# A change to a kernel

A Trainium2 kernel in raw Bass for eight cores. Each change is traced through the code before it is run; then its result is given, and at the end why.

## The inputs

From the reference program:

~~~python
kernel_name = 'mk_seq_postln_d1_jaxref_r8_9bd5e5'
_drawn_inputs = setup_inputs
def setup_inputs(seed: int=0):
    np.random.seed(seed)
    _w = jnp.asarray
    def _L0_attn_setup():
        import jax, jax.numpy as jnp
        import numpy as np
        B, S, E, H = (2, 256, 128, 16)
        D = E // H
        key = jax.random.key(seed)
        k1, k2, k3 = jax.random.split(key, 3)
        x = jax.random.normal(k1, (B, S, E), dtype=jnp.float32)
        lim_qkv = np.sqrt(6.0 / (E + 3 * E)).astype(np.float32)
        lim_out = np.sqrt(6.0 / (E + E)).astype(np.float32)
        w_qkv = jax.random.uniform(k2, (E, 3 * E), jnp.float32, -lim_qkv, lim_qkv)
        w_out = jax.random.uniform(k3, (E, E), jnp.float32, -lim_out, lim_out)
        return {'x': x, 'w_qkv': w_qkv, 'w_out': w_out}
    _L0_attn_in = _L0_attn_setup()
    def _L0_ffn_setup():
        import jax, jax.numpy as jnp
        import numpy as np
        E, H, I, K = (8, 128, 256, 2)
        B, S = (4, 256)
        key = jax.random.key(seed)
        k1, k2, k3, k4 = jax.random.split(key, 4)
        x = jax.random.normal(k1, (B, S, H), dtype=jnp.float32)
        router_w = jax.random.uniform(k2, (E, H), dtype=jnp.float32, minval=-1.0, maxval=1.0) / np.sqrt(H).astype(np.float32)
        w13 = jax.random.normal(k3, (E, H, 2 * I), dtype=jnp.float32) * 0.02
        w2 = jax.random.normal(k4, (E, I, H), dtype=jnp.float32) * 0.02
        return {'x': x, 'router_w': router_w, 'w13': w13, 'w2': w2}
    _L0_ffn_in = _L0_ffn_setup()
    _d = {'L0_attn_x': _L0_attn_in['x'], 'L0_attn_w_qkv': _L0_attn_in['w_qkv'], 'L0_attn_w_out': _L0_attn_in['w_out'], 'L0_ffn_router_w': _L0_ffn_in['router_w'], 'L0_ffn_w13': _L0_ffn_in['w13'], 'L0_ffn_w2': _L0_ffn_in['w2']}
    _x0 = _d['L0_attn_x']
    _d['L0_attn_x'] = jax.random.normal(jax.random.fold_in(jax.random.key(seed), 1), (4, 1024, 128), dtype=_x0.dtype)
    del _x0
    return _d
def setup_inputs(seed=0):
    import zlib
    import numpy as np
    out = dict(_drawn_inputs(seed))
    spreads = {}
    factors = {'L0_ffn_router_w': 8.0, 'L0_ffn_w13': 8.0, 'L0_ffn_w2': 8.0}
    for name, (base, spread) in spreads.items():
        noise = np.random.default_rng([zlib.crc32(name.encode()), seed]).standard_normal(out[name].shape)
        drawn = base * np.exp(spread * noise) if base else spread * noise
        out[name] = jnp.asarray(drawn.astype(out[name].dtype))
    for name, factor in factors.items():
        out[name] = (out[name] * factor).astype(out[name].dtype)
    return out
~~~

## The kernel

This version passes the check below. Parts that the changes do not touch are left out, as marked.

~~~python
from contextlib import ExitStack
import concourse.bass as bass
from concourse import mybir
F32 = mybir.dt.float32
BF16 = mybir.dt.bfloat16
F32R = mybir.dt.float32r
U32 = mybir.dt.uint32
ALU = mybir.AluOpType
ACT = mybir.ActivationFunctionType
AX_X = mybir.AxisListType.X
CORES = 8
P = 128
B, S, E = 4, 1024, 128
H, D = 16, 8
OWN = B * S // CORES
BANK = 512
GROUPS = 2
G = OWN // GROUPS
GT = G // P
KEY_TILES = S // P
PAIRS = H // 2
PGS = GROUPS * PAIRS
QH = 4
QUADS = GROUPS * H // QH
KT = 2
PER_PAIR = KEY_TILES // KT
PER_QUAD = 2 * PER_PAIR
ENTRIES = PGS * PER_PAIR
SCALE = float(D) ** -0.5
EPS = 1e-5
PARTS = 2
Q_PART = [0, 0, 1]
K_PART = [0, 1, 0]
TERMS = len(Q_PART)
STRIDE = TERMS + 1
SLOT = STRIDE * D
SLOTS = P // SLOT
DEPTH = H // SLOTS
SIGNS = 4
ROW_GROUPS = [(1, 2), (2, 4)]
AHEAD = 8
TURN_AFTER = 0
IDLE_STEP = 6
IDLE_FROM = 0
LATE_AT = [1, 2, 3, 5, 6]
TURN_OUT = 5
IDLE_COLS = 256
UNITS = 2 * GT
LAG = 2
PBUF = 4
VCOLS = 32
NX, NI = 8, 256
FIRST_SHARES = 2
TAKEN = 2
BLOCKS = NI // P
STEPS = GROUPS * NX
DLAG = 4
HBUF = 6
SILUS = 4
SLAG = 2
NORMS = 2 * GROUPS * GT
MINUS_ONES = -1.0058441162109375
def slot_of(pair):
    return (0, 2, 2, 0)[pair % 4], pair // 2
# ... lines 65 to 82 left out
LATE = [("q", 0), ("k", 0), ("k", 1), ("v", 0), ("v", 1)]
LATE_PARTS = 3
# ... lines 85 to 92 left out
FILLS = fill_order()
FILL_OF = {fill: i for i, fill in enumerate(FILLS)}
BUFFERS = 3
def buffer_of(kind, n):
    return (FILL_OF[kind, n] + BUFFERS - 1) % BUFFERS
def fill_before(kind, n):
    i = FILL_OF[kind, n] - BUFFERS
    return FILLS[i] if i >= 0 else None
def turn_step(pg):
    return (pg + 1) * UNITS - AHEAD + TURN_AFTER
def pair_turned_at(n):
    return [pg for pg in range(PGS) if turn_step(pg) == n]
def need(engine, semaphore, count):
    if count > 0:
        engine.wait_ge(semaphore, count)
def post_ln_block(nc, head_rows, xT, xres, w_qkv, w_out, router_t, w13, w2, out):
    share_scratch = nc.dram_tensor("share_scratch", (GROUPS, NX * GT, P), F32).ap()
    with ExitStack() as ctx:
        def sb(name, shape, dt=F32):
            return ctx.enter_context(nc.sbuf_tensor(name, shape, dt))
        def bank(name, columns=BANK):
            return ctx.enter_context(nc.psum_tensor(name, [P, columns], F32))
        def sem(name):
            return ctx.enter_context(nc.semaphore(name))
        ident = sb("ident", [P, P])
        ident_r = sb("ident_r", [P, P], F32R)
        minus_half = sb("minus_half", [P, NORMS])
        expert = sb("expert", [P, NX])
# ... lines 121 to 129 left out
        w2_sb = sb("w2_sb", [P, NX, BLOCKS, E])
# ... lines 131 to 134 left out
        QX = sb("QX", [P, DEPTH, OWN], F32R)
        KX = sb("KX", [P, DEPTH, S], F32R)
        VX = sb("VX", [P, KEY_TILES, H, VCOLS])
# ... lines 138 to 146 left out
        res_sb = sb("res_sb", [P, GT, E])
        stats = sb("stats", [P, NORMS, 6])
        moment = sb("moment", [P, NORMS, 2])
        var = sb("var", [P, 2, NORMS])
        x1_sb = sb("x1_sb", [P, GT, E])
        x1T_sb = sb("x1T_sb", [P, G])
        x1T_hi = sb("x1T_hi", [P, GROUPS, G], F32R)
        x1T_lo = sb("x1T_lo", [P, GROUPS, G], F32R)
# ... lines 155 to 157 left out
        taken = sb("taken", [P, GT, TAKEN, NX])
        prob = sb("prob", [P, GT, NX])
        weight = sb("weight", [P, 3, GT])
        taken_weight = sb("taken_weight", [P, GT, TAKEN])
        shares = sb("shares", [P, P // GT, GT])
        shares_sb = sb("shares_sb", [NX * GT, P])
        share_in = sb("share_in", [P, GROUPS, NX, G])
        out_sb = sb("out_sb", [P, GROUPS, GT, E])
        early = ExitStack()
        xT_sb = early.enter_context(nc.sbuf_tensor("xT_sb", [P, S], F32))
        q_parts = early.enter_context(nc.sbuf_tensor("q_parts", [P, PARTS, OWN], F32R))
        k_parts = early.enter_context(nc.sbuf_tensor("k_parts", [P, PARTS, S], F32R))
        early.close()
        silu_sb = sb("silu_sb", [P, SILUS, BLOCKS, G])
        hT = sb("hT", [P, HBUF, BLOCKS, G])
        yT_sb = sb("yT_sb", [P, G])
        wide = [bank(f"wide{i}", 2 * BANK) for i in range(BUFFERS)]
        psO = bank("psO")
        psM = bank("psM")
        psB = [wide[buffer_of("scores", ENTRIES - BUFFERS + i)] for i in range(BUFFERS)]
        psY = [psO[:, g * G:(g + 1) * G] for g in range(GROUPS)]
        y_turned_in = [[psM[:, t * P:(t + 1) * P] for t in range(GT)], [psB[(STEPS - 3 + t) % BUFFERS][:, 0:P] for t in range(GT)]]
        qk_in, v_in, signs_in = sem("qk_in"), sem("v_in"), sem("signs_in")
        weights_cleared, rows_spread = sem("weights_cleared"), sem("rows_spread")
        x_in = [sem(f"x_in{i}") for i in range(2)]
# ... lines 183 to 186 left out
        constants_ready, vx_ready = sem("constants_ready"), sem("vx_ready")
# ... lines 188 to 197 left out
        out_copied, out_turned, normalized = sem("out_copied"), sem("out_turned"), sem("normalized")
        att_turned, attT_ready, proj_ready = sem("att_turned"), sem("attT_ready"), sem("proj_ready")
        residual_ready, var_ready, root_ready = sem("residual_ready"), sem("var_ready"), sem("root_ready")
        x1_ready, x1_turned = sem("x1_ready"), sem("x1_turned")
        x1T_ready, x1T_high, x1T_split = sem("x1T_ready"), sem("x1T_high"), sem("x1T_split")
        logits_ready, shifted_ready, ranked_ready, router_exp = sem("logits_ready"), sem("shifted_ready"), sem("ranked_ready"), sem("router_exp")
        gates_ready, shares_turned = sem("gates_ready"), sem("shares_turned")
        shares_copied, shares_stored = sem("shares_copied"), sem("shares_stored")
        shares_in = [[sem(f"shares_in{g}_{piece}") for piece in range(2)] for g in range(GROUPS)]
        dve_step = sem("dve_step")
        gate_ready, up_ready, silu_done, up_used = sem("gate_ready"), sem("up_ready"), sem("silu_done"), sem("up_used")
        h_done = sem("h_done")
        y_ready, y_copied, y_turned = sem("y_ready"), sem("y_copied"), sem("y_turned")
        out_ready, out_stored = sem("out_ready"), sem("out_stored")
        FIRST = [(QX[:, 0, :], psO[:, :], 0, 0), (KX[:, 0, 0:BANK], psM[:, :], 1, 0), (KX[:, 0, BANK:S], wide[1][:, 0:BANK], 1, 1)]
        def late_bank(j):
            return (psO, psM, psO, psO, psM)[j]
        def parts_of(i, part):
            kind, half = LATE[i]
            return q_parts[:, part, :] if kind == "q" else k_parts[:, part, half * BANK:(half + 1) * BANK]
        def signs(kind):
            first = 0 if kind == "q" else 2
            return signs_sb[:, first:first + 1], signs_sb[:, first + 1:first + 2]
# ... lines 221 to 230 left out
        def lay_q(engine, i, t):
            lay_rows(engine, i, t, QX, q_parts, Q_PART[t], 1, q_rows_in)
        def lay_k(engine, i, t):
            lay_rows(engine, i, t, KX, k_parts, K_PART[t], LATE_PARTS, k_rows_in)
        Q_TERMS = list(range(TERMS))
        K_TERMS = sorted(range(TERMS), key=lambda t: K_PART[t])
        block = ctx.enter_context(nc.Block())
        @block.sync
        def _(sp):
            sp.dma_start(xT_sb[:, 0:BANK], xT[:, 0:BANK]).then_inc(x_in[0], 16)
            sp.wait_ge(qk_in, 16)
            sp.wait_ge(x_in[0], 16)
            sp.dma_start(xT_sb[:, BANK:S], xT[:, BANK:S]).then_inc(x_in[1], 16)
            sp.dma_start(w_v_sb[:, :], w_qkv[:, 2 * E:3 * E]).then_inc(v_in, 16)
            def load_expert(e):
                sp.dma_start(w13_in[:, e % WBUF, :], w13[e]).then_inc(experts_in[e], 16)
                sp.dma_start(w2_sb[:, e, :, :], w2[e].rearrange("(k p) h -> p k h", p=P)).then_inc(experts_in[e], 16)
            for e in range(2):
                load_expert(e)
            def load_shift(pg):
                g, pair = divmod(pg, PAIRS)
                slot, at = slot_of(pair)
                sp.wait_ge(shift_copied, pg + 1)
                row = slot * SLOT + TERMS
                first = QX[row:row + 1, at:at + 1, g * G:(g + 1) * G].bitcast(F32)
                sp.dma_start(bass.AP(first.tensor, first.offset, [[SLOT * DEPTH * OWN, 2], [P, GT], [1, P]]),
                             shift_sb[:, :].bitcast(F32)).then_inc(shift_in, 16)
            def spread_shares(g):
                sp.wait_ge(shares_copied, g + 1)
                sp.dma_start(share_scratch[g], shares_sb[:, :]).then_inc(shares_stored, 16)
                sp.wait_ge(shares_stored, (g + 1) * 16)
                for piece, (first, last) in enumerate(((0, FIRST_SHARES), (FIRST_SHARES, NX))):
                    row = share_scratch[g:g + 1, first * GT:last * GT, :].rearrange("o r p -> o (r p)")
                    sp.dma_start(share_in[:, g, first:last, :].rearrange("p e t -> p (e t)"),
                                 row.to_broadcast([P, (last - first) * G])).then_inc(shares_in[g][piece], 16)
            sp.wait_ge(kx_cleared, 1)
            sp.wait_ge(q_cleared, 1)
            for t in Q_TERMS:
                lay_q(sp, 0, t)
            for pg in range(PGS):
                load_shift(pg)
                if pg == 0:
                    for t in K_TERMS:
                        if K_PART[t] == 1:
                            lay_k(sp, 0, t)
                    for t in Q_TERMS:
                        lay_q(sp, 1, t)
                if pg == 1:
                    for t in K_TERMS:
                        lay_k(sp, 1, t)
                if pg == 2:
                    for e in range(2, WBUF):
                        load_expert(e)
                if pg == 4:
                    sp.dma_start(wout_sb[:, :], w_out).then_inc(weights_in, 16)
                    sp.dma_start(router_sb[:, :], router_t).then_inc(weights_in, 16)
                    sp.dma_start(xres_sb[:, :, :, :], xres.rearrange("p (g t h) -> p g t h", g=GROUPS, t=GT)).then_inc(xres_in, 16)
                if 3 <= pg < 3 + NX - WBUF:
                    e = WBUF + pg - 3
                    sp.wait_ge(w_split, e - WBUF + 1)
                    load_expert(e)
            for g in range(GROUPS):
                spread_shares(g)
            for g in range(GROUPS):
                sp.wait_ge(out_ready, g + 1)
                sp.dma_start(out[:, g * GT * E:(g + 1) * GT * E].rearrange("p (t h) -> p t h", t=GT),
                             out_sb[:, g, :, :]).then_inc(out_stored, 16)
            sp.wait_ge(out_stored, GROUPS * 16)
        @block.gpsimd
        def _(pool):
            nc.gpsimd.memset(ident[:, :], 0.0).then_inc(ident_step, 1)
            pool.wait_ge(ident_step, 1)
            nc.gpsimd.affine_select(out=ident[:, :], in_=ident[:, :], compare_op=ALU.not_equal, fill=1.0, base=0,
                                    pattern=[[-1, P]], channel_multiplier=1).then_inc(ident_ready, 1)
            nc.gpsimd.memset(KX[:, 1:DEPTH, :].rearrange("p a t -> p (a t)").bitcast(F32), -1.0).then_inc(kx_cleared, 1)
            nc.gpsimd.memset(VX[:, :, :, :], 0.0).then_inc(ident_step, 1)
            pool.wait_ge(ident_step, 2)
            nc.gpsimd.memset(VX[:, :, :, D:D + 1], 1.0).then_inc(vx_ready, 1)
            nc.gpsimd.memset(minus_half[:, :], -0.5)
            for e in range(NX):
                nc.gpsimd.memset(expert[:, e:e + 1], float(e))
            nc.gpsimd.memset(shares[:, :, :], 0.0).then_inc(constants_ready, 1)
            def low_part(i):
                pool.wait_ge(part_high, i + 1)
                pool.wait_ge(late_read, i + 1)
                nc.gpsimd.tensor_tensor(parts_of(i, 1), late_x[:, i, :], parts_of(i, 0).bitcast(F32), ALU.subtract).then_inc(part_low, 1)
            def low_weights(e):
                pool.wait_ge(w_high, e + 1)
                nc.gpsimd.tensor_tensor(w13_lo[:, e, :], w13_in[:, e % WBUF, :], w13_hi[:, e, :].bitcast(F32), ALU.subtract).then_inc(w_split, 1)
            def root(n):
                pool.wait_ge(var_ready, n + 1)
                blocks = slice(n * GT, (n + 1) * GT)
                nc.gpsimd.tensor_tensor(var[:, 0, blocks], moment[:, blocks, 1], minus_half[:, blocks], ALU.pow).then_inc(root_ready, 1)
            def low_tokens(g):
                pool.wait_ge(x1T_high, g + 1)
                nc.gpsimd.tensor_tensor(x1T_lo[:, g, :], x1T_sb[:, :], x1T_hi[:, g, :].bitcast(F32), ALU.subtract).then_inc(x1T_split, 1)
            for i in range(LATE_PARTS):
                low_part(i)
            for e in range(NX):
                low_weights(e)
            root(0)
            low_tokens(0)
            root(1)
            low_tokens(1)
            root(2)
            root(3)
        @block.tensor
        def _(pe):
# ... lines 339 to 402 left out
            def take_misc(reader, count):
                if misc_reader:
                    pe.wait_ge(*misc_reader.pop())
                misc_reader.append((reader, count))
# ... lines 407 to 433 left out
            def turn_att(g):
                take_misc(attT_ready, g + 1)
                pe.wait_ge(normalized, (g + 1) * QUADS // GROUPS)
                for t in range(GT):
                    last = nc.tensor.transpose(psM[:, t * P:(t + 1) * P], att_sb[:, g, t, :], ident[:, :])
                last.then_inc(att_turned, 1)
# ... lines 440 to 446 left out
            def turn_x1(g):
                take_misc(x1T_ready, g + 1)
                pe.wait_ge(x1_ready, g + 1)
                for t in range(GT):
                    last = nc.tensor.transpose(psM[:, t * P:(t + 1) * P], x1_sb[:, t, :], ident[:, :])
                last.then_inc(x1_turned, 1)
            def route(g):
                take_misc(ranked_ready, g + 1)
                for t in range(GT):
                    last = nc.tensor.matmul(psM[:, t * NX:(t + 1) * NX], x1T_sb[:, t * P:(t + 1) * P], router_sb[:, :], start=True, stop=True)
                last.then_inc(logits_ready, 1)
            def turn_shares(g):
                take_misc(shares_copied, g + 1)
                pe.wait_ge(gates_ready, g + 1)
                nc.tensor.transpose(psM[:, 0:P], shares[:, :, :].rearrange("p e t -> p (e t)"), ident[:, :]).then_inc(shares_turned, 1)
            def turn_y():
                take_misc(out_ready, 1)
                pe.wait_ge(y_copied, 1)
                for t in range(GT):
                    nc.tensor.transpose(y_turned_in[0][t], yT_sb[:, t * P:(t + 1) * P], ident[:, :]).then_inc(y_turned, 1)
            def last_down():
                f = STEPS - 1
                pe.wait_ge(h_done, f + 1)
                pe.wait_ge(up_used, f)
                pe.wait_ge(out_copied, PGS)
                for t in range(GT):
                    for blk in range(BLOCKS):
                        nc.tensor.matmul(y_turned_in[1][t], hT[:, f % HBUF, blk, t * P:(t + 1) * P], w2_sb[:, f % NX, blk, :], start=(blk == 0), stop=False)
                pe.wait_ge(y_copied, 2)
                for t in range(GT):
                    nc.tensor.matmul(y_turned_in[1][t], yT_sb[:, t * P:(t + 1) * P], ident[:, :], start=False, stop=True).then_inc(y_turned, 1)
            def three_passes(target, high, low, high_t, low_t):
                nc.tensor.matmul(target, high, high_t, start=True, stop=False)
                nc.tensor.matmul(target, high, low_t, start=False, stop=False)
                return nc.tensor.matmul(target, low, high_t, start=False, stop=True)
            def gate_or_up(f, which):
                g, e = divmod(f, NX)
                tokens = x1T_hi[:, g, :], x1T_lo[:, g, :]
                for blk in range(BLOCKS):
                    cols = slice(which * NI + blk * P, which * NI + (blk + 1) * P)
                    at = which * BANK + blk * G
                    last = three_passes(psB[f % BUFFERS][:, at:at + G], w13_hi[:, e, cols], w13_lo[:, e, cols], *tokens)
                return last
            def gate(f):
                if f % NX == 0:
                    pe.wait_ge(x1T_split, f // NX + 1)
                if f == 0:
                    pe.wait_ge(w_split, NX)
                    pe.wait_ge(max_done, ENTRIES)
                    pe.wait_ge(ident_rounded, 1)
                if f < BUFFERS:
                    pe.wait_ge(exp_done, ENTRIES - BUFFERS + 1 + f)
                need(pe, silu_done, f - BUFFERS + 1)
                gate_or_up(f, 0).then_inc(gate_ready, 1)
            def up(f):
                need(pe, up_used, f - BUFFERS + 1)
                gate_or_up(f, 1).then_inc(up_ready, 1)
            def down(f):
                g, e = divmod(f, NX)
                y_bank = psY[g]
                if e == 0:
                    need(pe, y_copied, g)
                    nc.tensor.matmul(y_bank, ident_r[:, :], x1T_hi[:, g, :], start=True, stop=False)
                    nc.tensor.matmul(y_bank, ident_r[:, :], x1T_lo[:, g, :], start=False, stop=False)
                pe.wait_ge(h_done, f + 1)
                for blk in range(BLOCKS):
                    last = nc.tensor.matmul(y_bank, w2_sb[:, e, blk, :], hT[:, f % HBUF, blk, :], start=False,
                                            stop=(f in (NX - 1, STEPS - 2) and blk == BLOCKS - 1))
                last.then_inc(y_ready, 1)
            for n in range(-AHEAD, ENTRIES + LAG):
                if 0 <= n < ENTRIES:
                    score(n)
# ... lines 519 to 540 left out
                    turn_x1(0)
                if n == AT_ROUTE:
                    route(0)
                if n == AT_SHARES:
                    turn_shares(0)
                if n == ENTRIES - 1:
                    gate(0)
                if n == ENTRIES:
                    up(0)
            for f in range(1, STEPS + DLAG - 1):
                if f < STEPS:
                    gate(f)
                if f == 1:
# ... lines 554 to 563 left out
                    turn_att(1)
                if f >= DLAG:
                    down(f - DLAG)
                if f == NX - 1:
                    turn_shares(1)
                if f == NX + 5:
                    turn_y()
            last_down()
        @block.scalar
        def _(act):
            act.dma_start(w_qk_sb[:, :, :].rearrange("p k c -> p (k c)"), w_qkv[:, 0:2 * E]).then_inc(qk_in, 16)
# ... lines 575 to 579 left out
            for which in range(2):
                rows = w_rows_sb[:, which, :].rearrange("p (s r) -> p s r", r=STRIDE)
                nc.scalar.copy(rows[:, :, 0:TERMS], w_qk_sb[:, which, 0:SLOTS * D].unsqueeze(2)
                               .to_broadcast([P, SLOTS * D, TERMS])).then_inc(rows_spread, 1)
            def lift_first(i):
                if i == 0:
                    act.wait_ge(signs_in, 16)
                act.wait_ge(projected, i + 1)
                scale, bias = signs("q" if i == 0 else "k")
                nc.scalar.activation(lift[:, i, :], FIRST[i][1], ACT.Identity, scale=scale, bias=bias).then_inc(lifted, 1)
# ... lines 590 to 615 left out
            def copy_attT(g):
                act.wait_ge(att_turned, g + 1)
                need(act, proj_ready, g)
                nc.scalar.copy(attT_sb[:, :], psM[:, 0:G]).then_inc(attT_ready, 1)
            def copy_x1T(g):
                act.wait_ge(x1_turned, g + 1)
                need(act, logits_ready, g)
                need(act, x1T_split, g)
                nc.scalar.copy(x1T_sb[:, :], psM[:, 0:G]).then_inc(x1T_ready, 1)
                act.wait_ge(x1T_ready, g + 1)
                nc.scalar.copy(x1T_hi[:, g, :], x1T_sb[:, :]).then_inc(x1T_high, 1)
            def router_exps(g):
                act.wait_ge(shifted_ready, g + 1)
                nc.scalar.activation(prob[:, :, :], prob[:, :, :], ACT.Exp).then_inc(router_exp, 1)
            def copy_shares(g):
                act.wait_ge(shares_turned, g + 1)
                need(act, shares_stored, g * 16)
                nc.scalar.copy(shares_sb[:, :], psM[0:NX * GT, 0:P]).then_inc(shares_copied, 1)
            for i in range(len(FIRST)):
                lift_first(i)
            for n in range(-AHEAD, ENTRIES):
# ... lines 637 to 651 left out
                if n == 3:
                    act.wait_ge(ident_ready, 1)
                    nc.scalar.copy(ident_r[:, :], ident[:, :]).then_inc(ident_rounded, 1)
                if n == AT_TURN:
                    copy_attT(0)
# ... lines 657 to 659 left out
            copy_out(PGS - 1)
            def silu(f):
                act.wait_ge(gate_ready, f + 1)
                need(act, h_done, f - SILUS + 1)
                nc.scalar.activation(silu_sb[:, f % SILUS].rearrange("p b t -> p (b t)"), psB[f % BUFFERS][:, 0:BANK], ACT.Silu).then_inc(silu_done, 1)
            def copy_y(g):
                act.wait_ge(y_ready, (g + 1) * NX - g)
                need(act, y_turned, g * GT)
                nc.scalar.copy(yT_sb[:, :], psY[g]).then_inc(y_copied, 1)
            for f in range(STEPS):
                silu(f)
                if f == 1:
                    copy_attT(1)
                if f == 5:
                    copy_x1T(1)
                if f == NX - 1:
                    copy_shares(1)
                if f == 6:
                    router_exps(1)
                if f == NX + 3:
                    copy_y(0)
            copy_y(1)
        @block.vector
        def _(dve):
            nc.vector.memset(zero_sb[:, :], 0.0).then_inc(zero_ready, 1)
            nc.vector.memset(w_rows_sb[:, :, :], 0.0).then_inc(weights_cleared, 1)
            def lay_first(i):
                rows, source, _, _ = FIRST[i]
                dve.wait_ge(lifted, i + 1)
                nc.vector.tensor_tensor(rows, source, lift[:, i, :].bitcast(F32), ALU.add).then_inc(first_laid, 1)
            nc.vector.memset(QX[:, 1:DEPTH, :].rearrange("p a t -> p (a t)").bitcast(F32), 0.0).then_inc(q_cleared, 1)
            for i in range(2):
# ... lines 692 to 703 left out
            def step(instruction):
                instruction.then_inc(dve_step, 1)
                made[0] += 1
            def settle():
                dve.wait_ge(dve_step, made[0])
            def link(instruction):
                step(instruction)
                settle()
            def normalize(i):
                g, quad = divmod(i, QUADS // GROUPS)
                turned = psM[:, 0:G].rearrange("p (h t c) -> p h t c", t=GT, c=VCOLS)
                dve.wait_ge(out_turned, i + 1)
                link(nc.vector.reciprocal(inv_sum[:, :, :], turned[:, :, :, D]))
                heads = att_sb[:, g, :, quad * QH * D:(quad + 1) * QH * D].rearrange("p t (h d) -> p h t d", d=D)
                nc.vector.tensor_tensor(heads, turned[:, :, :, 0:D], inv_sum[:, :, :].unsqueeze(3).to_broadcast([P, QH, GT, D]),
                                        ALU.mult).then_inc(normalized, 1)
            def statistics(n, src, t):
                step(nc.vector.bn_stats(stats[:, n * GT + t, :], src))
            def moments(n):
                settle()
                for block in range(n * GT, (n + 1) * GT):
                    last = nc.vector.bn_aggr(moment[:, block, :], stats[:, block, :])
                step(last)
            def add_eps(n):
                settle()
                variances = moment[:, n * GT:(n + 1) * GT, 1]
                nc.vector.tensor_scalar(variances, variances, EPS, None, ALU.add).then_inc(var_ready, 1)
            def inverse_root(n):
                blocks = slice(n * GT, (n + 1) * GT)
                dve.wait_ge(root_ready, n + 1)
                inverse, factor = (var[:, m, blocks] for m in range(2))
                link(nc.vector.tensor_tensor(factor, inverse, inverse, ALU.mult))
                link(nc.vector.scalar_tensor_tensor(out=factor, in0=factor, scalar=-0.5, in1=moment[:, blocks, 1], op0=ALU.mult, op1=ALU.mult))
                link(nc.vector.scalar_tensor_tensor(out=inverse, in0=factor, scalar=1.5, in1=inverse, op0=ALU.add, op1=ALU.mult))
            def residual(g):
                dve.wait_ge(proj_ready, g + 1)
                if g == 0:
                    dve.wait_ge(xres_in, 16)
                nc.vector.tensor_tensor(res_sb[:, :, :], psM[:, 0:G].rearrange("p (t h) -> p t h", t=GT), xres_sb[:, g], ALU.add).then_inc(residual_ready, 1)
            def residual_statistics(g, t):
                dve.wait_ge(residual_ready, g + 1)
                statistics(g, res_sb[:, t, :], t)
            def norm1(g):
                need(dve, x1_turned, g)
                for t in range(GT):
                    n = g * GT + t
                    last = nc.vector.tensor_scalar(x1_sb[:, t, :], res_sb[:, t, :], moment[:, n, 0:1], var[:, 0, n:n + 1],
                                                   ALU.subtract, ALU.mult)
                last.then_inc(x1_ready, 1)
            def rank_logits(g):
                dve.wait_ge(logits_ready, g + 1)
                for t in range(GT):
                    last = nc.vector.max(ranked[:, t, :], psM[:, t * NX:(t + 1) * NX])
                link(last)
                nc.vector.tensor_tensor(prob[:, :, :], ranked[:, :, :], ranked[:, :, 0:1].to_broadcast([P, GT, NX]),
                                        ALU.subtract).then_inc(shifted_ready, 1)
                for t in range(GT):
                    last = nc.vector.max_index(ranked_at[:, t, :], ranked[:, t, :], psM[:, t * NX:(t + 1) * NX])
                last.then_inc(ranked_ready, 1)
            def keep_x1T():
                dve.wait_ge(x1_turned, 1)
                nc.vector.tensor_copy(x1T_sb[:, :], psM[:, 0:G]).then_inc(x1T_ready, 1)
                dve.wait_ge(x1T_ready, 1)
                nc.vector.tensor_copy(x1T_hi[:, 0, :], x1T_sb[:, :]).then_inc(x1T_high, 1)
            def keep_shares():
                dve.wait_ge(shares_turned, 1)
                nc.vector.tensor_copy(shares_sb[:, :], psM[0:NX * GT, 0:P]).then_inc(shares_copied, 1)
            def mark_taken(g):
                if g == 0:
                    dve.wait_ge(constants_ready, 1)
                dve.wait_ge(ranked_ready, g + 1)
                link(nc.vector.tensor_copy(taken_at[:, :, :], ranked_at[:, :, 0:TAKEN]))
                for t in range(GT):
                    last = nc.vector.tensor_tensor(taken[:, t], taken_at[:, t, :].unsqueeze(2).to_broadcast([P, TAKEN, NX]),
                                                   expert[:, :].unsqueeze(1).to_broadcast([P, TAKEN, NX]), ALU.is_equal)
                step(last)
            def share(g):
                dve.wait_ge(router_exp, g + 1)
                total, pair, inverse = (weight[:, k] for k in range(3))
                nc.vector.tensor_tensor(pair, prob[:, :, 0], prob[:, :, 1], ALU.add)
                link(nc.vector.tensor_reduce(total, prob[:, :, :], AX_X, ALU.add))
                link(nc.vector.scalar_tensor_tensor(out=pair, in0=total, scalar=1e-6, in1=pair, op0=ALU.mult, op1=ALU.add))
                link(nc.vector.reciprocal(inverse, pair))
                link(nc.vector.tensor_tensor(taken_weight[:, :, :], prob[:, :, 0:TAKEN], inverse.unsqueeze(2).to_broadcast([P, GT, TAKEN]), ALU.mult))
                for t in range(GT):
                    last = nc.vector.tensor_tensor(taken[:, t], taken[:, t], taken_weight[:, t, :].unsqueeze(2).to_broadcast([P, TAKEN, NX]), ALU.mult)
                link(last)
                need(dve, shares_turned, g)
                nc.vector.tensor_tensor(shares[:, 0:NX, :].rearrange("p e t -> p t e"), taken[:, :, 0, :], taken[:, :, 1, :],
                                        ALU.add).then_inc(gates_ready, 1)
            for n in range(-AHEAD, ENTRIES):
                m = n + AHEAD
                if m < ENTRIES:
# ... lines 797 to 820 left out
                    share(0)
                if n == LAST_TURN:
                    normalize(n // PER_QUAD - 1)
                if n == AT_SHARES:
                    keep_shares()
            def up_times(f):
                dve.wait_ge(silu_done, f + 1)
                dve.wait_ge(up_ready, f + 1)
                silu = silu_sb[:, f % SILUS]
                nc.vector.tensor_tensor(silu, psB[f % BUFFERS][:, BANK:2 * BANK].rearrange("p (b t) -> p b t", b=BLOCKS), silu, ALU.mult).then_inc(up_used, 1)
            def share_times(f):
                g, e = divmod(f, NX)
                if e in (0, FIRST_SHARES):
                    dve.wait_ge(shares_in[g][0 if e == 0 else 1], 16)
                dve.wait_ge(up_used, f + 1)
                need(dve, y_ready, f - HBUF + 1)
                nc.vector.tensor_tensor(hT[:, f % HBUF], silu_sb[:, f % SILUS], share_in[:, g, e, :].unsqueeze(1).to_broadcast([P, BLOCKS, G]),
                                        ALU.mult).then_inc(h_done, 1)
            def norm2(g):
                dve.wait_ge(y_turned, (g + 1) * GT)
                for t in range(GT):
                    n = (GROUPS + g) * GT + t
                    last = nc.vector.tensor_scalar(out_sb[:, g, t, :], y_turned_in[g][t], moment[:, n, 0:1], var[:, 0, n:n + 1],
                                                   ALU.subtract, ALU.mult)
                last.then_inc(out_ready, 1)
            def statistics2(g):
                for t in range(GT):
                    dve.wait_ge(y_turned, g * GT + (t + 1 if g else GT))
                    statistics(GROUPS + g, y_turned_in[g][t], t)
                moments(GROUPS + g)
                add_eps(GROUPS + g)
            normalize(QUADS - 1)
            for f in range(STEPS):
                up_times(f)
                if f == 1:
                    residual(1)
                    for t in range(GT):
# ... lines 858 to 862 left out
                    norm1(1)
                if f == 6:
                    share(1)
                if f >= SLAG:
                    share_times(f - SLAG)
                if f == 5:
                    rank_logits(1)
                    mark_taken(1)
                if f == NX + 5:
                    statistics2(0)
            for f in range(STEPS - SLAG, STEPS):
                share_times(f)
            inverse_root(2)
            norm2(0)
            statistics2(1)
            inverse_root(3)
            norm2(1)
WBUF = 4
AT_TURN = ENTRIES // GROUPS + 14
AT_PROJECT = AT_TURN + 1
AT_X1 = ENTRIES - AHEAD + 1
AT_ROUTE = AT_X1 + 1
LAST_TURN = AT_X1 + 3
AT_SHARES = AT_X1 + 4
def kernel(L0_attn_x, L0_attn_w_qkv, L0_attn_w_out, L0_ffn_router_w, L0_ffn_w13, L0_ffn_w2):
    import numpy as np
    import concourse.bacc as bacc
# ... lines 890 to 902 left out
    for core in range(CORES):
# ... lines 904 to 913 left out
    args = [nc.dram_tensor(n, in_maps[0][n].shape, mybir.dt.from_np(in_maps[0][n].dtype), kind="ExternalInput").ap() for n in names]
    out = nc.dram_tensor("out", (P, GROUPS * GT * E), F32, kind="ExternalOutput").ap()
# ... lines 916 to 920 left out
~~~

## The check

Each version is built for the chip and then run in the instruction-level simulator with its race detector on. The run must end, and the outputs must be finite and agree with the reference within bounds. A version can fail by a data race, a semaphore race, a deadlock, NaN or inf, wrong values, a read of memory that it has not written, or a refusal by the build. The simulator fills memory that was never written with NaN and refuses most reads of bytes that still belong to an earlier tile. The race detector takes semaphore waits and drains, with what follows from them, as order. Queue order serves between TensorE's matmuls and transposes, except in the row-tile case below; on another engine it does not order a compute instruction's write after an earlier compute instruction's read, whatever the distance. It also counts as data races, when nothing orders them, two engines on one PSUM bank and 32-partition quadrant, reads included; two matmuls from different row tiles of one tiling mode into one bank and quadrant; and two Pool instructions in which different Q7 cores both read or both write the same 16 partitions, the cores being counted from each operand's start partition. A wait on an engine's compute instruction covers its earlier compute instructions. Most reads of SBUF or PSUM bytes last written under another tensor's name are refused, padding included.

## Change 1, to the kernel above

~~~diff
--- before.py
+++ after.py
@@ -50,14 +50,12 @@
 PBUF = 4
 VCOLS = 32
 NX, NI = 8, 256
-FIRST_SHARES = 2
 TAKEN = 2
 BLOCKS = NI // P
 STEPS = GROUPS * NX
 DLAG = 4
 HBUF = 6
 SILUS = 4
-SLAG = 2
 NORMS = 2 * GROUPS * GT
 MINUS_ONES = -1.0058441162109375
 def slot_of(pair):
@@ -106,7 +104,6 @@
     if count > 0:
         engine.wait_ge(semaphore, count)
 def post_ln_block(nc, head_rows, xT, xres, w_qkv, w_out, router_t, w13, w2, out):
-    share_scratch = nc.dram_tensor("share_scratch", (GROUPS, NX * GT, P), F32).ap()
     with ExitStack() as ctx:
         def sb(name, shape, dt=F32):
             return ctx.enter_context(nc.sbuf_tensor(name, shape, dt))
@@ -148,7 +145,7 @@
         stats = sb("stats", [P, NORMS, 6])
         moment = sb("moment", [P, NORMS, 2])
         var = sb("var", [P, 2, NORMS])
-        x1_sb = sb("x1_sb", [P, GT, E])
+        x1_sb = sb("x1_sb", [P, GROUPS, GT, E])
         x1T_sb = sb("x1T_sb", [P, G])
         x1T_hi = sb("x1T_hi", [P, GROUPS, G], F32R)
         x1T_lo = sb("x1T_lo", [P, GROUPS, G], F32R)
@@ -159,9 +156,8 @@
         prob = sb("prob", [P, GT, NX])
         weight = sb("weight", [P, 3, GT])
         taken_weight = sb("taken_weight", [P, GT, TAKEN])
-        shares = sb("shares", [P, P // GT, GT])
-        shares_sb = sb("shares_sb", [NX * GT, P])
-        share_in = sb("share_in", [P, GROUPS, NX, G])
+        shares = sb("shares", [P, GROUPS, NX, GT])
+        y_sb = sb("y_sb", [P, GROUPS, GT, E])
         out_sb = sb("out_sb", [P, GROUPS, GT, E])
         early = ExitStack()
         xT_sb = early.enter_context(nc.sbuf_tensor("xT_sb", [P, S], F32))
@@ -170,13 +166,14 @@
         early.close()
         silu_sb = sb("silu_sb", [P, SILUS, BLOCKS, G])
         hT = sb("hT", [P, HBUF, BLOCKS, G])
-        yT_sb = sb("yT_sb", [P, G])
         wide = [bank(f"wide{i}", 2 * BANK) for i in range(BUFFERS)]
         psO = bank("psO")
         psM = bank("psM")
         psB = [wide[buffer_of("scores", ENTRIES - BUFFERS + i)] for i in range(BUFFERS)]
-        psY = [psO[:, g * G:(g + 1) * G] for g in range(GROUPS)]
-        y_turned_in = [[psM[:, t * P:(t + 1) * P] for t in range(GT)], [psB[(STEPS - 3 + t) % BUFFERS][:, 0:P] for t in range(GT)]]
+        def y_bank(f, t):
+            if f == STEPS - 1 and t == GT - 1:
+                return psB[(STEPS - 3) % BUFFERS][:, 0:P]
+            return (psM if f > NX and f % 2 == 1 else psO)[:, t * P:(t + 1) * P]
         qk_in, v_in, signs_in = sem("qk_in"), sem("v_in"), sem("signs_in")
         weights_cleared, rows_spread = sem("weights_cleared"), sem("rows_spread")
         x_in = [sem(f"x_in{i}") for i in range(2)]
@@ -201,13 +198,10 @@
         x1_ready, x1_turned = sem("x1_ready"), sem("x1_turned")
         x1T_ready, x1T_high, x1T_split = sem("x1T_ready"), sem("x1T_high"), sem("x1T_split")
         logits_ready, shifted_ready, ranked_ready, router_exp = sem("logits_ready"), sem("shifted_ready"), sem("ranked_ready"), sem("router_exp")
-        gates_ready, shares_turned = sem("gates_ready"), sem("shares_turned")
-        shares_copied, shares_stored = sem("shares_copied"), sem("shares_stored")
-        shares_in = [[sem(f"shares_in{g}_{piece}") for piece in range(2)] for g in range(GROUPS)]
         dve_step = sem("dve_step")
-        gate_ready, up_ready, silu_done, up_used = sem("gate_ready"), sem("up_ready"), sem("silu_done"), sem("up_used")
+        gate_ready, up_ready, silu_done = sem("gate_ready"), sem("up_ready"), sem("silu_done")
         h_done = sem("h_done")
-        y_ready, y_copied, y_turned = sem("y_ready"), sem("y_copied"), sem("y_turned")
+        y_ready, y_added = sem("y_ready"), sem("y_added")
         out_ready, out_stored = sem("out_ready"), sem("out_stored")
         FIRST = [(QX[:, 0, :], psO[:, :], 0, 0), (KX[:, 0, 0:BANK], psM[:, :], 1, 0), (KX[:, 0, BANK:S], wide[1][:, 0:BANK], 1, 1)]
         def late_bank(j):
@@ -255,14 +249,6 @@
                 first = QX[row:row + 1, at:at + 1, g * G:(g + 1) * G].bitcast(F32)
                 sp.dma_start(bass.AP(first.tensor, first.offset, [[SLOT * DEPTH * OWN, 2], [P, GT], [1, P]]),
                              shift_sb[:, :].bitcast(F32)).then_inc(shift_in, 16)
-            def spread_shares(g):
-                sp.wait_ge(shares_copied, g + 1)
-                sp.dma_start(share_scratch[g], shares_sb[:, :]).then_inc(shares_stored, 16)
-                sp.wait_ge(shares_stored, (g + 1) * 16)
-                for piece, (first, last) in enumerate(((0, FIRST_SHARES), (FIRST_SHARES, NX))):
-                    row = share_scratch[g:g + 1, first * GT:last * GT, :].rearrange("o r p -> o (r p)")
-                    sp.dma_start(share_in[:, g, first:last, :].rearrange("p e t -> p (e t)"),
-                                 row.to_broadcast([P, (last - first) * G])).then_inc(shares_in[g][piece], 16)
             sp.wait_ge(kx_cleared, 1)
             sp.wait_ge(q_cleared, 1)
             for t in Q_TERMS:
@@ -290,8 +276,6 @@
                     sp.wait_ge(w_split, e - WBUF + 1)
                     load_expert(e)
             for g in range(GROUPS):
-                spread_shares(g)
-            for g in range(GROUPS):
                 sp.wait_ge(out_ready, g + 1)
                 sp.dma_start(out[:, g * GT * E:(g + 1) * GT * E].rearrange("p (t h) -> p t h", t=GT),
                              out_sb[:, g, :, :]).then_inc(out_stored, 16)
@@ -308,8 +292,8 @@
             nc.gpsimd.memset(VX[:, :, :, D:D + 1], 1.0).then_inc(vx_ready, 1)
             nc.gpsimd.memset(minus_half[:, :], -0.5)
             for e in range(NX):
-                nc.gpsimd.memset(expert[:, e:e + 1], float(e))
-            nc.gpsimd.memset(shares[:, :, :], 0.0).then_inc(constants_ready, 1)
+                last = nc.gpsimd.memset(expert[:, e:e + 1], float(e))
+            last.then_inc(constants_ready, 1)
             def low_part(i):
                 pool.wait_ge(part_high, i + 1)
                 pool.wait_ge(late_read, i + 1)
@@ -448,33 +432,13 @@
                 take_misc(x1T_ready, g + 1)
                 pe.wait_ge(x1_ready, g + 1)
                 for t in range(GT):
-                    last = nc.tensor.transpose(psM[:, t * P:(t + 1) * P], x1_sb[:, t, :], ident[:, :])
+                    last = nc.tensor.transpose(psM[:, t * P:(t + 1) * P], x1_sb[:, g, t, :], ident[:, :])
                 last.then_inc(x1_turned, 1)
             def route(g):
                 take_misc(ranked_ready, g + 1)
                 for t in range(GT):
                     last = nc.tensor.matmul(psM[:, t * NX:(t + 1) * NX], x1T_sb[:, t * P:(t + 1) * P], router_sb[:, :], start=True, stop=True)
                 last.then_inc(logits_ready, 1)
-            def turn_shares(g):
-                take_misc(shares_copied, g + 1)
-                pe.wait_ge(gates_ready, g + 1)
-                nc.tensor.transpose(psM[:, 0:P], shares[:, :, :].rearrange("p e t -> p (e t)"), ident[:, :]).then_inc(shares_turned, 1)
-            def turn_y():
-                take_misc(out_ready, 1)
-                pe.wait_ge(y_copied, 1)
-                for t in range(GT):
-                    nc.tensor.transpose(y_turned_in[0][t], yT_sb[:, t * P:(t + 1) * P], ident[:, :]).then_inc(y_turned, 1)
-            def last_down():
-                f = STEPS - 1
-                pe.wait_ge(h_done, f + 1)
-                pe.wait_ge(up_used, f)
-                pe.wait_ge(out_copied, PGS)
-                for t in range(GT):
-                    for blk in range(BLOCKS):
-                        nc.tensor.matmul(y_turned_in[1][t], hT[:, f % HBUF, blk, t * P:(t + 1) * P], w2_sb[:, f % NX, blk, :], start=(blk == 0), stop=False)
-                pe.wait_ge(y_copied, 2)
-                for t in range(GT):
-                    nc.tensor.matmul(y_turned_in[1][t], yT_sb[:, t * P:(t + 1) * P], ident[:, :], start=False, stop=True).then_inc(y_turned, 1)
             def three_passes(target, high, low, high_t, low_t):
                 nc.tensor.matmul(target, high, high_t, start=True, stop=False)
                 nc.tensor.matmul(target, high, low_t, start=False, stop=False)
@@ -499,20 +463,21 @@
                 need(pe, silu_done, f - BUFFERS + 1)
                 gate_or_up(f, 0).then_inc(gate_ready, 1)
             def up(f):
-                need(pe, up_used, f - BUFFERS + 1)
+                need(pe, h_done, f - BUFFERS + 1)
                 gate_or_up(f, 1).then_inc(up_ready, 1)
             def down(f):
-                g, e = divmod(f, NX)
-                y_bank = psY[g]
-                if e == 0:
-                    need(pe, y_copied, g)
-                    nc.tensor.matmul(y_bank, ident_r[:, :], x1T_hi[:, g, :], start=True, stop=False)
-                    nc.tensor.matmul(y_bank, ident_r[:, :], x1T_lo[:, g, :], start=False, stop=False)
+                e = f % NX
+                if f == 0:
+                    pe.wait_ge(out_copied, PGS)
                 pe.wait_ge(h_done, f + 1)
-                for blk in range(BLOCKS):
-                    last = nc.tensor.matmul(y_bank, w2_sb[:, e, blk, :], hT[:, f % HBUF, blk, :], start=False,
-                                            stop=(f in (NX - 1, STEPS - 2) and blk == BLOCKS - 1))
-                last.then_inc(y_ready, 1)
+                if f == NX + 1:
+                    pe.wait_ge(ranked_ready, GROUPS)
+                need(pe, y_added, (f if f <= NX + 1 else f - 1) * GT)
+                for t in range(GT):
+                    for blk in range(BLOCKS):
+                        last = nc.tensor.matmul(y_bank(f, t), hT[:, f % HBUF, blk, t * P:(t + 1) * P], w2_sb[:, e, blk, :],
+                                                start=(blk == 0), stop=(blk == BLOCKS - 1))
+                    last.then_inc(y_ready, 1)
             for n in range(-AHEAD, ENTRIES + LAG):
                 if 0 <= n < ENTRIES:
                     score(n)
@@ -541,13 +506,11 @@
                     turn_x1(0)
                 if n == AT_ROUTE:
                     route(0)
-                if n == AT_SHARES:
-                    turn_shares(0)
                 if n == ENTRIES - 1:
                     gate(0)
                 if n == ENTRIES:
                     up(0)
-            for f in range(1, STEPS + DLAG - 1):
+            for f in range(1, STEPS + DLAG):
                 if f < STEPS:
                     gate(f)
                 if f == 1:
@@ -564,11 +527,6 @@
                     turn_att(1)
                 if f >= DLAG:
                     down(f - DLAG)
-                if f == NX - 1:
-                    turn_shares(1)
-                if f == NX + 5:
-                    turn_y()
-            last_down()
         @block.scalar
         def _(act):
             act.dma_start(w_qk_sb[:, :, :].rearrange("p k c -> p (k c)"), w_qkv[:, 0:2 * E]).then_inc(qk_in, 16)
@@ -627,10 +585,6 @@
             def router_exps(g):
                 act.wait_ge(shifted_ready, g + 1)
                 nc.scalar.activation(prob[:, :, :], prob[:, :, :], ACT.Exp).then_inc(router_exp, 1)
-            def copy_shares(g):
-                act.wait_ge(shares_turned, g + 1)
-                need(act, shares_stored, g * 16)
-                nc.scalar.copy(shares_sb[:, :], psM[0:NX * GT, 0:P]).then_inc(shares_copied, 1)
             for i in range(len(FIRST)):
                 lift_first(i)
             for n in range(-AHEAD, ENTRIES):
@@ -662,23 +616,14 @@
                 act.wait_ge(gate_ready, f + 1)
                 need(act, h_done, f - SILUS + 1)
                 nc.scalar.activation(silu_sb[:, f % SILUS].rearrange("p b t -> p (b t)"), psB[f % BUFFERS][:, 0:BANK], ACT.Silu).then_inc(silu_done, 1)
-            def copy_y(g):
-                act.wait_ge(y_ready, (g + 1) * NX - g)
-                need(act, y_turned, g * GT)
-                nc.scalar.copy(yT_sb[:, :], psY[g]).then_inc(y_copied, 1)
             for f in range(STEPS):
                 silu(f)
                 if f == 1:
                     copy_attT(1)
                 if f == 5:
                     copy_x1T(1)
-                if f == NX - 1:
-                    copy_shares(1)
                 if f == 6:
                     router_exps(1)
-                if f == NX + 3:
-                    copy_y(0)
-            copy_y(1)
         @block.vector
         def _(dve):
             nc.vector.memset(zero_sb[:, :], 0.0).then_inc(zero_ready, 1)
@@ -744,10 +689,9 @@
                 dve.wait_ge(residual_ready, g + 1)
                 statistics(g, res_sb[:, t, :], t)
             def norm1(g):
-                need(dve, x1_turned, g)
                 for t in range(GT):
                     n = g * GT + t
-                    last = nc.vector.tensor_scalar(x1_sb[:, t, :], res_sb[:, t, :], moment[:, n, 0:1], var[:, 0, n:n + 1],
+                    last = nc.vector.tensor_scalar(x1_sb[:, g, t, :], res_sb[:, t, :], moment[:, n, 0:1], var[:, 0, n:n + 1],
                                                    ALU.subtract, ALU.mult)
                 last.then_inc(x1_ready, 1)
             def rank_logits(g):
@@ -765,9 +709,6 @@
                 nc.vector.tensor_copy(x1T_sb[:, :], psM[:, 0:G]).then_inc(x1T_ready, 1)
                 dve.wait_ge(x1T_ready, 1)
                 nc.vector.tensor_copy(x1T_hi[:, 0, :], x1T_sb[:, :]).then_inc(x1T_high, 1)
-            def keep_shares():
-                dve.wait_ge(shares_turned, 1)
-                nc.vector.tensor_copy(shares_sb[:, :], psM[0:NX * GT, 0:P]).then_inc(shares_copied, 1)
             def mark_taken(g):
                 if g == 0:
                     dve.wait_ge(constants_ready, 1)
@@ -788,9 +729,7 @@
                 for t in range(GT):
                     last = nc.vector.tensor_tensor(taken[:, t], taken[:, t], taken_weight[:, t, :].unsqueeze(2).to_broadcast([P, TAKEN, NX]), ALU.mult)
                 link(last)
-                need(dve, shares_turned, g)
-                nc.vector.tensor_tensor(shares[:, 0:NX, :].rearrange("p e t -> p t e"), taken[:, :, 0, :], taken[:, :, 1, :],
-                                        ALU.add).then_inc(gates_ready, 1)
+                step(nc.vector.tensor_tensor(shares[:, g].rearrange("p e t -> p t e"), taken[:, :, 0, :], taken[:, :, 1, :], ALU.add))
             for n in range(-AHEAD, ENTRIES):
                 m = n + AHEAD
                 if m < ENTRIES:
@@ -821,37 +760,38 @@
                     share(0)
                 if n == LAST_TURN:
                     normalize(n // PER_QUAD - 1)
-                if n == AT_SHARES:
-                    keep_shares()
             def up_times(f):
                 dve.wait_ge(silu_done, f + 1)
                 dve.wait_ge(up_ready, f + 1)
-                silu = silu_sb[:, f % SILUS]
-                nc.vector.tensor_tensor(silu, psB[f % BUFFERS][:, BANK:2 * BANK].rearrange("p (b t) -> p b t", b=BLOCKS), silu, ALU.mult).then_inc(up_used, 1)
-            def share_times(f):
+                need(dve, y_ready, (f - HBUF + 1) * GT)
+                nc.vector.tensor_tensor(hT[:, f % HBUF], psB[f % BUFFERS][:, BANK:2 * BANK].rearrange("p (b t) -> p b t", b=BLOCKS),
+                                        silu_sb[:, f % SILUS], ALU.mult).then_inc(h_done, 1)
+            def add_expert(f, t):
                 g, e = divmod(f, NX)
-                if e in (0, FIRST_SHARES):
-                    dve.wait_ge(shares_in[g][0 if e == 0 else 1], 16)
-                dve.wait_ge(up_used, f + 1)
-                need(dve, y_ready, f - HBUF + 1)
-                nc.vector.tensor_tensor(hT[:, f % HBUF], silu_sb[:, f % SILUS], share_in[:, g, e, :].unsqueeze(1).to_broadcast([P, BLOCKS, G]),
-                                        ALU.mult).then_inc(h_done, 1)
+                dve.wait_ge(y_ready, f * GT + t + 1 if f == STEPS - 1 else (f + 1) * GT)
+                if e == 0:
+                    settle()
+                else:
+                    dve.wait_ge(y_added, (f - 1) * GT + t + 1)
+                former = x1_sb if e == 0 else y_sb
+                nc.vector.scalar_tensor_tensor(out=y_sb[:, g, t, :], in0=y_bank(f, t), scalar=shares[:, g, e, t:t + 1],
+                                               in1=former[:, g, t, :], op0=ALU.mult, op1=ALU.add).then_inc(y_added, 1)
             def norm2(g):
-                dve.wait_ge(y_turned, (g + 1) * GT)
                 for t in range(GT):
                     n = (GROUPS + g) * GT + t
-                    last = nc.vector.tensor_scalar(out_sb[:, g, t, :], y_turned_in[g][t], moment[:, n, 0:1], var[:, 0, n:n + 1],
+                    last = nc.vector.tensor_scalar(out_sb[:, g, t, :], y_sb[:, g, t, :], moment[:, n, 0:1], var[:, 0, n:n + 1],
                                                    ALU.subtract, ALU.mult)
                 last.then_inc(out_ready, 1)
             def statistics2(g):
                 for t in range(GT):
-                    dve.wait_ge(y_turned, g * GT + (t + 1 if g else GT))
-                    statistics(GROUPS + g, y_turned_in[g][t], t)
+                    dve.wait_ge(y_added, ((g + 1) * NX - 1) * GT + t + 1)
+                    statistics(GROUPS + g, y_sb[:, g, t, :], t)
                 moments(GROUPS + g)
                 add_eps(GROUPS + g)
             normalize(QUADS - 1)
-            for f in range(STEPS):
-                up_times(f)
+            for f in range(STEPS + DLAG):
+                if f < STEPS:
+                    up_times(f)
                 if f == 1:
                     residual(1)
                     for t in range(GT):
@@ -863,17 +803,17 @@
                     norm1(1)
                 if f == 6:
                     share(1)
-                if f >= SLAG:
-                    share_times(f - SLAG)
+                if f >= DLAG:
+                    for t in range(GT):
+                        add_expert(f - DLAG, t)
                 if f == 5:
                     rank_logits(1)
                     mark_taken(1)
-                if f == NX + 5:
+                if f == NX + DLAG:
                     statistics2(0)
-            for f in range(STEPS - SLAG, STEPS):
-                share_times(f)
-            inverse_root(2)
-            norm2(0)
+                if f == NX + DLAG + 2:
+                    inverse_root(2)
+                    norm2(0)
             statistics2(1)
             inverse_root(3)
             norm2(1)
@@ -883,7 +823,6 @@
 AT_X1 = ENTRIES - AHEAD + 1
 AT_ROUTE = AT_X1 + 1
 LAST_TURN = AT_X1 + 3
-AT_SHARES = AT_X1 + 4
 def kernel(L0_attn_x, L0_attn_w_qkv, L0_attn_w_out, L0_ffn_router_w, L0_ffn_w13, L0_ffn_w2):
     import numpy as np
     import concourse.bacc as bacc
~~~

### Trace

1. Hunks in order.
- Constants `FIRST_SHARES`, `SLAG` and DRAM `share_scratch` go.
- `x1_sb` becomes [P,2,2,128]. `shares` becomes [P,2,8,2]. `y_sb` [P,2,2,128] is new. `shares_sb`, `share_in` and `yT_sb` go.
- `psY` and `y_turned_in` become `y_bank(f, t)` over psO, psM and psB[1].
- Semaphores for shares, `up_used`, `y_copied` and `y_turned` go; `y_added` arrives.
- SP loses `spread_shares`. Pool loses the shares memset; `constants_ready` moves to the last `expert` memset.
- PE loses `turn_shares`, `turn_y` and `last_down`. `up` waits on `h_done`. `down` is token-major. The loop runs to f=19.
- ACT loses `copy_shares` and `copy_y`.
- DVE: `norm1` loses a wait, `share` ends in `step`, `up_times` writes hT, `add_expert` replaces `share_times`, and the second norm reads `y_sb`.

2. Names and space. The printed code has no remaining use of a removed name. SBUF falls: `share_in` alone was 16 KiB, against 2 KiB for `y_sb` and 1 KiB more for `x1_sb`. Unprinted lines (183-197, 519-540, 554-563, 797-820, 858-862 and others) are not guessed at.

3. Arithmetic of `down`. `matmul(y_bank(f, t), hT[:, slot, blk, tokens], w2_sb[:, e, blk, :])` contracts 128 inner rows and gives [128 tokens, 128 E], start at blk 0, stop at blk 1. For t=1 in the same bank, start clears the bank's written bits. By the Trainium skill's PSUM page only bits are cleared, not data, and the t=0 group has finished, so its data stays. `add_expert` forms y·share + former. The share is per token, so applying it after the down projection equals applying it to h. The x1 base enters through `former = x1_sb` at e=0, replacing the old identity products. The values agree.

4. Legality. `scalar_tensor_tensor` has in0 in PSUM, in1 and out in SBUF, and scalar `shares[:, g, e, t:t+1]` as [P,1]. That is one PSUM tensor input, and all start at partition 0. The shares output `"p e t -> p t e"` is [P,2,8], like `taken[:, :, 0, :]`. All 16 entries per group are written, so the lost memset leaves no gap. Legal.

5. Can PE write a bank that DVE reads? The wait is `(f if f <= NX + 1 else f - 1) * GT`.
- f=0: `out_copied >= PGS`, which covers ACT's last read of psO.
- f=1: y_added 2, the adds of f=0. f=8: 16. All these use psO, serially.
- f=9: psM, wait 18.
- f=10: psO, wait 18, so the adds of f=8, its last psO user, are done. The DVE may read psM meanwhile.
- f=11: psM, wait 20, so f=9 is added.
- f=15: wait 28, so f=13, the former psM user, is added.
In the other direction, `add_expert` waits y_ready (f+1)*2, so both token tiles are finished. For f=15 t=0 it waits 31 and reads psM while PE writes t=1 into another bank, psB[(16-3)%3] = psB[1].

6. Is psB[1] free at f=15? Its last step is f=13. `down(15)` waits h_done 16, and each h_done follows that step's silu_done and up read. Step 15 itself sits in psB[0]. Free.

7. psM before f=9. Group 1 uses it for attention, projection, x1 and logits. `down(9)` waits ranked_ready 2, whose increment sits on `max_index`, the last reader. ACT's x1T copy was waited for by route(1)'s `take_misc(ranked_ready, 2)`, which pops the x1T_ready entry. With `turn_shares(0)` gone, the next `take_misc` pops (ranked_ready, 1) or the normalized entry directly; the order holds.

8. Buffers. hT[f%6]: `need(dve, y_ready, (f - 5) * 2)` covers down(f-6); f=6 waits 2. silu_sb[f%4]: ACT waits h_done f-3, i.e. up_times(f-4). The up bank: `up(f)` waits h_done f-2, i.e. up_times(f-3). hT overlays the early tensors, but its first write waits for up_ready, behind `gate(0)`'s max_done ENTRIES, and each slot is fully written before PE reads it. No race here.

9. DVE read-after-write in `add_expert`. At e=0, `settle()` waits on every counted step; the last op of `share(g)` is a `step` issued after `norm1(g)`, and a wait covers earlier instructions, so x1_sb and shares have landed. At e>0 it waits y_added (f-1)*2+t+1, the previous add of the same tile: f=1,t=0 gives 1; f=15,t=1 gives 30. y_sb group 1 starts at e=0 from x1_sb and never reads unwritten bytes.

10. Does the removed `need(dve, x1_turned, g)` matter? It protected x1_sb from group 1's write over group 0's; separate group slots remove the conflict. Removed `shares_turned` likewise, since shares has a slot per group. `taken`, `prob` and `weight` reused by group 1 are behind links in `rank_logits(1)` and `mark_taken(1)`, which settle past share(0)'s final step.

11. Deadlock question. PE trip k ends in down(k-4), needing at most add_expert(k-5) from DVE trip k-1. DVE trip k needs down(k-4) of PE trip k. up_times(k) needs down(k-6), PE trip k-2. These regress. The risky trip is 5: `rank_logits(1)` waits for route(1), whose line is unprinted. The old `turn_shares(1)` at f=7 needed its results, so route(1) is issued by trip 7. At trip 6 down(2) needs y_added 4, add_expert(1), which stands ahead of `rank_logits(1)` in DVE trip 5. Residual and norm1 also stand ahead of the adds. No cycle shows. The last trip f=19 runs down(15) and add_expert(15).

12. Second norm. statistics2(0) at f=12 waits y_added 15 and 16; the adds of f=7 ran in trip 11. inverse_root(2) at f=14 waits root_ready 3; Pool reaches root(2) after low_tokens(1), which group 1 already needed. Group 1 waits 31 and 32. norm2 follows linked steps, and out_ready still gates the store.

13. Pool. `constants_ready` on the eighth memset still covers the other columns and minus_half. `root` reads minus_half behind var_ready, which is downstream of Pool's later increments such as part_low.

14. Weighing. No fault was found. The riskiest access is PE writing psO/psM while DVE adds the previous expert; `need(pe, y_added, ...)` closes it, with psB[1] closed by h_done 16. Residual doubt rests on unprinted scheduling lines. The forecast is a pass.

Verdict before the run: it passes the check (chance of passing: 88 in 100).

### Result

The version passed the check. It also gave the right result on a Trainium2 chip.

## Why change 1 passed

A near version failed with a data race:

~~~text
PsumBankConflict: PSUM bank conflict (core 0): DVE READ(psO) and the earlier PE WRITE(psO) both use PSUM bank 6, partitions 0-31, and nothing orders them: the earlier instruction is PE instruction #1030 and engine DVE is only synchronized with PE instructions through #1028.
Prior Instruction I-1542 :  PE Matmult out=[dt.float32@psO_set+128:[[512, 128], [1, 128]]] in=[dt.float32@w2_sb_set+128:[[2048, 128], [1, 128]], dt.float32@hT_set+384:[[3072, 128], [1, 128]]] start_tensor_calc=False stop_tensor_calc=True tile_size=(128, 128) tile_position=(0, 0)  update:S[y_ready]++1
[cut]
~~~

From that version to this one:

~~~diff
--- before.py
+++ after.py
@@ -171,5 +171,8 @@
         psM = bank("psM")
         psB = [wide[buffer_of("scores", ENTRIES - BUFFERS + i)] for i in range(BUFFERS)]
-        psY = [psO[:, half * G:(half + 1) * G] for half in range(2)]
+        def y_bank(f, t):
+            if f == STEPS - 1 and t == GT - 1:
+                return psB[(STEPS - 3) % BUFFERS][:, 0:P]
+            return (psM if f > NX and f % 2 == 1 else psO)[:, t * P:(t + 1) * P]
         qk_in, v_in, signs_in = sem("qk_in"), sem("v_in"), sem("signs_in")
         weights_cleared, rows_spread = sem("weights_cleared"), sem("rows_spread")
@@ -468,8 +471,10 @@
                     pe.wait_ge(out_copied, PGS)
                 pe.wait_ge(h_done, f + 1)
-                need(pe, y_added, (f - 1) * GT)
+                if f == NX + 1:
+                    pe.wait_ge(ranked_ready, GROUPS)
+                need(pe, y_added, (f if f <= NX + 1 else f - 1) * GT)
                 for t in range(GT):
                     for blk in range(BLOCKS):
-                        last = nc.tensor.matmul(psY[f % 2][:, t * P:(t + 1) * P], hT[:, f % HBUF, blk, t * P:(t + 1) * P], w2_sb[:, e, blk, :],
+                        last = nc.tensor.matmul(y_bank(f, t), hT[:, f % HBUF, blk, t * P:(t + 1) * P], w2_sb[:, e, blk, :],
                                                 start=(blk == 0), stop=(blk == BLOCKS - 1))
                     last.then_inc(y_ready, 1)
@@ -764,5 +769,5 @@
             def add_expert(f, t):
                 g, e = divmod(f, NX)
-                dve.wait_ge(y_ready, f * GT + t + 1)
+                dve.wait_ge(y_ready, f * GT + t + 1 if f == STEPS - 1 else (f + 1) * GT)
                 if e == 0:
                     settle()
@@ -770,5 +775,5 @@
                     dve.wait_ge(y_added, (f - 1) * GT + t + 1)
                 former = x1_sb if e == 0 else y_sb
-                nc.vector.scalar_tensor_tensor(out=y_sb[:, g, t, :], in0=psY[f % 2][:, t * P:(t + 1) * P], scalar=shares[:, g, e, t:t + 1],
+                nc.vector.scalar_tensor_tensor(out=y_sb[:, g, t, :], in0=y_bank(f, t), scalar=shares[:, g, e, t:t + 1],
                                                in1=former[:, g, t, :], op0=ALU.mult, op1=ALU.add).then_inc(y_added, 1)
             def norm2(g):
~~~

The place that could most easily break is PE writing one PSUM bank while DVE reads a product from it, whether the same expert's other token tile or the previous expert's. By the Trainium skill's PSUM page, two engines on one bank and quadrant collide even at different columns.

The near version alternated two halves of psO, `psO[:, half * G:(half + 1) * G]`, with `need(pe, y_added, (f - 1) * GT)` and a DVE wait of `f * GT + t + 1`. Its message names a DVE read of psO against a PE matmul at `psO_set+128` that increments `y_ready`: DVE was ordered through #1028, the conflicting write is #1030. The offsets `w2_sb_set+128` and `hT_set+384` place that matmul at f=0, t=1, blk=1, and two matmuls earlier stands the last one of t=0. So this is DVE reading tile t=0 after its own count while PE writes t=1 in the same bank.

Three changes close it here: the DVE wait for the reported pair, the PE wait and `y_bank` for the same overlap between experts and at the last step. DVE waits for `(f + 1) * GT` except at the last step, so both tiles are done. PE waits `f * GT` up to f=9, so psO is fully read before it is rewritten. From f=9, `y_bank` alternates psM and psO, so `(f - 1) * GT` suffices: at f=10 the wait is 18, which covers f=8. At f=15 DVE waits for 31, and t=1 lies in psB[1]. `ranked_ready` at 2 frees psM for f=9.

The trace in hindsight. The forecast was right, and step 5 decided it: its waits 2, 16, 18, 18, 20, 28 and 31 recount correctly.

Step 7 rests on unprinted lines where it says "the next `take_misc` pops (ranked_ready, 1) or the normalized entry directly". Each `take_misc` pops the entry the previous call appended, and no printed call registers `normalized`; as `normalize` reads psM, a call in the lines left out may do so. `turn_att(1)` also waits for that semaphore separately. `down(9)` still waits for `ranked_ready` 2.

Step 11 leans on the unprinted place of `route(1)`; step 13 guesses at `part_low` as the link for `minus_half`. The pass in the simulator settles the doubts over unprinted lines, and the chip run separately gave the right result.

To carry over. When PE products are handed to DVE tile by tile, check that each semaphore wait covers every PE write to the whole bank and quadrant, not just the tile read, and that PE's next write waits for that bank's last reader.
